# A change to a kernel

A Trainium2 kernel in raw Bass. Each change is traced through the code before it is run; then its result is given, and at the end why.

## The inputs

From the reference program:

~~~python
kernel_name = 'mk_gnn_resnorm_d2_gnn_r8_7e2000'
~~~

The reference program's inputs, by name, type and shape:

~~~text
x: float32 [12500, 256]
src: int32 [200000]
dst: int32 [200000]
edge_attr_4: float32 [200000, 4]
edge_attr_8: float32 [200000, 8]
L0_gnn_W: float32 [256, 256]
L0_gnn_att_src: float32 [4, 64]
L0_gnn_att_dst: float32 [4, 64]
L0_gnn_bias: float32 [256]
L0_gnn_skip_W: float32 [256, 256]
L1_gnn_w1_s: float32 [64, 64]
L1_gnn_w1_v: float32 [64, 64]
L1_gnn_wsc_s: float32 [64, 64]
L1_gnn_wsc_v: float32 [64, 64]
L1_gnn_w2_s: float32 [128, 64]
L1_gnn_w2_v: float32 [128, 64]
L1_gnn_fc_w1: float32 [8, 64]
L1_gnn_fc_w2: float32 [64, 64]
L1_gnn_fc_w3: float32 [64, 256]
L1_gnn_g_s: float32 [64]
L1_gnn_g_v: float32 [64]
~~~

## The kernel

This version passes the check below. Parts that the changes do not touch are left out, as marked.

~~~python
from contextlib import ExitStack
import numpy as np
import concourse.bass as bass
from concourse import mybir
F32 = mybir.dt.float32
BF16 = mybir.dt.bfloat16
I32 = mybir.dt.int32
U16 = mybir.dt.uint16
ALU = mybir.AluOpType
ACT = mybir.ActivationFunctionType
AX = mybir.AxisListType
RMAX = bass.bass_isa.ReduceOp.max
ds = bass.ds
P = 128
NO_NODE = 1 << 20
GROUP = 4
PAIR = 2
CHUNK = 7
TURN = 4
def sizes(n_nodes, n_edges):
    nb = -(-n_nodes // (P * 2 * CHUNK)) * 2 * CHUNK
    ew = -(-n_edges // P)
    t = -(-(ew + nb - 1) // P) * P
    return nb, nb * P, ew, t
def wait(eng, s, value):
    if not (isinstance(value, int) and value <= 0):
        eng.wait_ge(s, value)
def wait_apart(eng, s, value):
    if not (isinstance(value, int) and value <= 0):
        eng.wait_ge(s, value)
        eng.nop(nofuse=True)
def landed(g, slot, dmas=1):
    return dmas * (16 // TURN * g + 16 - 16 // TURN * slot)
def steps(eng, n, lead, tail, step):
    first, last = 2 * TURN, (n - lead) // TURN * TURN
    for g in range(-lead, first):
        step(g, g % TURN, lambda v: 0 <= v < n)
    with eng.Fori(first // TURN, last // TURN) as i:
        for slot in range(TURN):
            step(i * TURN + slot, slot, lambda v: True)
    for g in range(last, n + tail):
        step(g, g % TURN, lambda v: 0 <= v < n)
def kernel_body(nc, x, xT, edges_sd, window_ends, ea8, ea4, W, WT, att_src, att_dst, bias, skip_W,
                                w1_s, w1_v, wsc_s, wsc_v, w2_s, w2_v, fc_w1, fc_w2, fc_w3, g_s, g_v, out,
                                n_nodes, n_edges):
    NB, NP, EW, T = sizes(n_nodes, n_edges)
    D = x.shape[1]
    H, C = att_src.shape
    MUL = w1_s.shape[0]
    NBAS = fc_w1.shape[0]
    HW = D + H
    WR = D + 4
    OR = D + 1
    NG, NU, NC = T // GROUP, T // PAIR, T // P
    NQ = -(-NC // 4)
    SLOPE, EPS = 0.2, 1e-5
    S8, S64 = float(1 / np.sqrt(float(NBAS))), float(1 / np.sqrt(float(MUL)))
    INV_SQRT3 = 0.5773502691896258
    assert NP <= 1 << 16 and D == 256 and H * C == D and MUL == C == 64 and NBAS == 8 and NB <= P and D == 4 * MUL
    def dram(name, shape, dt):
        return nc.dram_tensor(name, shape, dt).ap()
    h_tab = dram("h_tab", [NP, HW], F32)
    w_tab = dram("w_tab", [T * P, WR], F32)
    ot_tab = dram("ot_tab", [NG, P, GROUP * P], BF16)
    src_tab = dram("src_tab", [T, P], U16)
    x1_tab = dram("x1_tab", [NP, 2 * D], F32)
    ZERO = -(-(NP + P) // (NG * 32))
    part = [dram(f"part{k}", [NG * 32 * ZERO, OR], F32) for k in range(GROUP)]
    with ExitStack() as ctx:
        def sb(name, shape, dt=F32):
            return ctx.enter_context(nc.sbuf_tensor(name, shape, dt))
        def sem(name):
            return ctx.enter_context(nc.semaphore(name))
        def sems(prefix, names):
            return [sem(f"{prefix}_{n}") for n in names.split()]
        PS = ctx.enter_context(nc.psum_tensor("PS", [P, 8, 512], F32))
# ... lines 77 to 95 left out
        BIG = NB * 3 * D // 2
        big = sb("big", [P, BIG])
        ACC = BIG - NB * HW
        TABLES = 2 * EW + 2 * T + 4 * NC * P
        assert ACC * NB >= 0 and TABLES <= NB * HW and (3 * D // 2 - HW) * NB <= ACC
        acc = big[:, ACC:].rearrange("p (b d) -> p b d", d=HW)
        y3 = big[:, :].bitcast(BF16).rearrange("p (b i d) -> p b i d", i=3, d=D)
        tables = big[:, ACC:]
        ARENA = 10400
        arena = sb("arena", [P, ARENA])
        used = {}
        def cut_of(name, where, limit, n, at=None):
            at = used.get(name, 0) if at is None else at
            used[name] = at + n
            assert used[name] <= limit, (name, used[name], limit)
            return where[:, at:at + n]
        def cut(n, new_stage=False):
            return cut_of("arena", arena, ARENA, n, 0 if new_stage else None)
        def cut_b(n, new_stage=False):
            return cut_of("arena", arena, ARENA, n, B_KEPT if new_stage else None)
        def cut_a(n, new_stage=False):
            return cut_of("big", big, ACC, n, 0 if new_stage else None)
        ends = tables[0:NB, 0:2 * EW].rearrange("p (s w) -> p s w", s=2)
        iota_t = tables[:, 2 * EW:2 * EW + T]
        stepm = tables[0:NB, 2 * EW + T:2 * EW + 2 * T]
        at = 2 * EW + 2 * T
        sd_in = tables[:, at:at + 2 * NC * P].bitcast(I32).rearrange("p (c w e) -> p c w e", c=NC, w=2)
        sd_f = tables[:, at + 2 * NC * P:at + 4 * NC * P].rearrange("p (c w e) -> p c w e", c=NC, w=2)
        src_u = tables[:, at:at + NC * P // 2].bitcast(U16).rearrange("p (c e) -> p c e", c=NC)
        x_in = cut_a(4 * CHUNK * P, True).rearrange("p (s k n) -> p s k n", s=2, k=2)
        h_out = cut_a(2 * CHUNK * HW).rearrange("p (s k d) -> p s k d", s=2, k=CHUNK)
        bounds = cut_a(2)
        cnt = cut_a(8)
        two = cut_a(33)
        b128 = cut_a(NC)
        tile_col = cut_a(NC)
        wcol = cut_a(NC).bitcast(I32)
        skw = cut(2 * D, True).rearrange("p (k n) -> p k n", k=2)
        brow = cut(D)[0:1, :]
        wm = cut(4 * P).rearrange("p (k m u) -> p k m u", k=2, m=2)
        ones = cut(P)
        pself = cut(NB * H).rearrange("p (b h) -> p b h", h=H)
        rden = cut(NB * H).rearrange("p (b h) -> p b h", h=H)
        B_KEPT = used["arena"]
        iota_n = cut(P)
        zeros = cut(ZERO * OR)[0:32, :]
        fc1 = cut(P)[0:2 * NBAS, :]
        fc2 = cut(P)
        fc3 = cut(D)
        ac3 = cut(NB * 3 * H).bitcast(BF16).rearrange("p (b i h) -> p b i h", i=3, h=2 * H)
        dloc = cut(T // 2).bitcast(BF16)
        eat = cut(TURN * 2 * P).rearrange("p (s e) -> p s e", s=TURN)
        t1, t2, h1, h2 = (cut(2 * 2 * P).rearrange("p (s e) -> p s e", s=2) for _ in range(4))
        sh = cut(TURN * GROUP * 4).rearrange("p (s k d) -> p s k d", s=TURN, k=GROUP)
        upper = cut_a(P)
        Wx = cut_a(2 * (D + 2 * H)).rearrange("p (k n) -> p k n", k=2)
        WTs = cut_a(2 * D).rearrange("p (k n) -> p k n", k=2)
        att = cut_a(4 * H).rearrange("p (k n) -> p k n", k=2)
        logits = cut_a(NB * 3 * H).rearrange("p (b h) -> p b h", h=3 * H)
        lt = cut_a(NB * 2 * H).rearrange("p (b h) -> p b h", h=2 * H)
        m_buf = cut_a(HW + (H + 1) * P)
        m_row = m_buf[:, 0:HW]
        m_val = m_buf[:, HW:HW + H * P].rearrange("p (h e) -> p h e", h=H)
        m_out = m_buf[:, HW + H * P:HW + (H + 1) * P]
        m_idx = cut_a(1).bitcast(I32)
        m_dst = cut_a(1)
        m_red = cut_a(H)
        hg = cut_a(TURN * GROUP * HW, True).rearrange("p (s k d) -> p s k d", s=TURN, k=GROUP)
        oh = cut_a(TURN * GROUP * P).rearrange("p (s k n) -> p s k n", s=TURN, k=GROUP)
        ots = cut_a(TURN * GROUP * P // 2).bitcast(BF16).rearrange("p (s k e) -> p s k e", s=TURN, k=GROUP)
        wst = cut_a(TURN * GROUP * WR).rearrange("p (s k d) -> p s k d", s=TURN, k=GROUP)
        otp = PS[:, 0, 0:GROUP * P // 2].bitcast(BF16).rearrange("p (k e) -> p k e", k=GROUP)
        sidx = cut_a(TURN * GROUP).bitcast(I32).rearrange("p (s k) -> p s k", s=TURN)
        za = cut_a(2 * GROUP * H).rearrange("p (s k h) -> p s k h", s=2, k=GROUP)
        ad = cut_a(4 * GROUP * H).rearrange("p (s k h) -> p s k h", s=2, k=GROUP)
        zb = cut_a(2 * GROUP * H).rearrange("p (s k h) -> p s k h", s=2, k=GROUP)
        b_h = cut_b(TURN * D, True).rearrange("p (s d) -> p s d", s=TURN)
        b_x = cut_b(TURN * D).rearrange("p (s d) -> p s d", s=TURN)
        b_xT = cut_b(TURN * 2 * P).rearrange("p (s k n) -> p s k n", s=TURN, k=2)
        b_v = cut_b(TURN * D).rearrange("p (s d) -> p s d", s=TURN)
        b_e = cut_b(TURN * D).rearrange("p (s d) -> p s d", s=TURN)
# ... lines 177 to 180 left out
        mv = sb("mv", [P, TURN, 4])
        wt = cut(TURN * PAIR * WR, True).rearrange("p (s k d) -> p s k d", s=TURN, k=PAIR)
        c_ot = cut(2 * GROUP * P // 2).bitcast(BF16).rearrange("p (s k e) -> p s k e", s=2, k=GROUP)
        mid = cut(2 * PAIR * 6 * MUL).rearrange("p (s k c u) -> p s k c u", s=2, k=PAIR, c=6)
# ... lines 185 to 196 left out
        Y_BANK, T_BANK, O_BANK, OT_BANK, SUM_BANK = (0, 1), (2, 3), 4, (5, 6), 7
        oT = PS[:, 5:7, :].rearrange("p b n -> p (b n)")[:, P:6 * P].rearrange("p (j e) -> p j e", j=5)
        OT_S, OT_A, OT_D = 0, 1, (3, 2, 4)
# ... lines 200 to 202 left out
        c_num = sb("c_num", [P, TURN, PAIR, 2])
        d_p = cut(TURN * GROUP * OR, True).rearrange("p (s k d) -> p s k d", s=TURN, k=GROUP)
        d_x = cut(TURN * 2 * D).rearrange("p (s d) -> p s d", s=TURN)
        d_o = cut(TURN * D).rearrange("p (s d) -> p s d", s=TURN)
# ... lines 207 to 216 left out
        s_hps, s_hev, s_sdin, s_sdf, s_sdst, s_sdp, s_sdT, s_amax, s_gmax, s_lg, s_self, s_acc0, s_dl = sems(
            "s", "hps hev sdin sdf sdst sdp sdT amax gmax lg self acc0 dl")
        (s_idx, s_oh, s_otp, s_ots, s_ad, s_z, s_p, s_msg, s_agg, s_acc, s_f1, s_t1, s_h1, s_f2, s_t2, s_h2, s_f3,
         s_wev) = sems("a", "idx oh otp ots ad z p msg agg acc f1 t1 h1 f2 t2 h2 f3 wev")
        slots = "0 1 2 3"
        s_hg, s_otst, s_ea, s_sh, s_wst = (sems(f"a_{n}", slots) for n in ("hg", "otst", "ea", "sh", "wst"))
        (s_rden, s_bt, s_bsum, s_bskip, s_bv, s_bm, s_be, s_belu, s_bs, s_bmv, s_brstd, s_bx1, s_bxp, s_bxT, s_by,
         s_bout, s_br, s_bmid, s_blo) = sems(
# ... lines 225 to 234 left out
        TAB_WINDOWS, TAB_STEPS = 5, 8
        SD_PARTS = 2
        LG_PARTS, LG_SELF = 10, 13
        HUGE, RANGE = 1e30, 60.0
        IN_RANGE = "both rows are clamped to their range where they are built"
        N_W_ATT = 2 + 2 * H
        N_W = 2 + 8 + 3 + 2 * 6 + 4
        NCH = NB // CHUNK
        xv = xT.rearrange("(k p) n -> p k n", p=P)
        x1b = x1_tab.rearrange("(b p) d -> b p d", p=P)
        def one(v, i):
            return v[ds(i, 1)].rearrange("o p d -> (o p) d")
        def when_wide(eng):
            eng.wait_ge(s_flag, 1)
            return eng.If(eng.value_load(wide[:, :], min_val=0, max_val=1) > 0)
        def numbers(eng, row, at, n, below):
            return nc.values_load_multi_w_load_instructions(row[:, ds(at, n)], engines=(eng.engine,), min_val=0,
                                                            max_val=below - 1,
                                                            skip_runtime_bounds_check_because=IN_RANGE)[1]
        @block.sync
        def _(sp):
            loads = [0]
            def load(to, what, done=s_w):
                sp.dma_start(to, what).then_inc(done, 16)
                loads[0] += 1
# ... lines 260 to 268 left out
            def load_x(c, s, before):
                wait(sp, s_hps, before)
                sp.dma_start(x_in[:, s, :, :], xv[:, :, ds(c * (CHUNK * P), CHUNK * P)]).then_inc(s_xin[s], 16)
# ... lines 272 to 283 left out
            for i in range(2):
                load(fc1[i * NBAS:(i + 1) * NBAS, i * MUL:(i + 1) * MUL], fc_w1)
                load(fc2[i * MUL:(i + 1) * MUL, i * MUL:(i + 1) * MUL], fc_w2)
                for to, of in ((0, 0), (1, 2), (2, 1), (3, 3)):
# ... lines 288 to 300 left out
            def step_a(g, s, there):
                e = (s + 3) % TURN
                if there(g + 3):
                    wait(sp, s_f1, g)
                    sp.dma_start(eat[0:2 * NBAS, e, :], one(ea8, g + 3)).then_inc(s_ea[e], 16)
                if there(g):
                    for k in range(GROUP):
# ... lines 308 to 369 left out
            def step_d(b, s, there):
                if there(b + 4):
                    wait(sp, s_dsum, b + 1)
                    for k in range(GROUP):
                        sp.dma_start(d_p[:, s, k, :], one(pb[k], b + 4)).then_inc(s_din[s], 16)
                n = (s + 2) % TURN
                if there(b + 2):
                    wait(sp, s_dz, b - 1)
                    sp.dma_start(d_x[:, n, :], one(x1b, b + 2)).then_inc(s_dx[n], 16)
# ... lines 379 to 382 left out
        def _(pool):
            g = nc.gpsimd
            g.iota(iota_n[:, :], [[1, P]], base=0, channel_multiplier=0, allow_small_or_imprecise_dtypes=True)
            g.iota(part_no[:, :], [[0, 1]], base=0, channel_multiplier=1, allow_small_or_imprecise_dtypes=True)
            g.iota(trash[:, :], [[0, 1]], base=NP, channel_multiplier=1, allow_small_or_imprecise_dtypes=True)
            g.iota(bounds[:, :], [[P, 2]], base=0, channel_multiplier=P, allow_small_or_imprecise_dtypes=True)
            g.iota(tile_col[:, :], [[P, NC]], base=0, channel_multiplier=1, allow_small_or_imprecise_dtypes=True)
            g.iota(iota_t, [[1, T]], base=0, channel_multiplier=0, allow_small_or_imprecise_dtypes=True)
            g.iota(rank_i[:, :], [[0, 1]], base=187 << 23, channel_multiplier=-(1 << 23))
            g.memset(half[:, :], -0.5).then_inc(s_iota, 1)
            pool.wait_ge(s_win, 1)
            for c in range(NC):
                pool.indirect_dma_start(sd_in[:, c, :, :].rearrange("p w e -> p (w e)"), None, edges_sd,
                                        bass.IndirectOffsetOnAxis(ap=wcol[:, c:c + 1], axis=0)
                                        ).then_inc(s_sdin, 16)
            if NB * HW > TABLES:
                g.memset(tables[:, TABLES:], 0.0).then_inc(s_acc0, 1)
            hv = h_tab.rearrange("(c k p) d -> c p k d", k=CHUNK, p=P)
            def store_h(c, s):
                wait_apart(pool, s_hev, 2 * CHUNK * (c + 1))
                pool.dma_start(hv[ds(c, 1)].rearrange("o p k d -> (o p) k d"), h_out[:, s, :, :]
                               ).then_inc(s_hst[s], 16)
# ... lines 405 to 422 left out
            def step_a(g, s, there):
                if there(g):
                    wait_apart(pool, s_idx, g + 1)
                    for k in range(GROUP):
                        wait_apart(pool, s_agg, GROUP * (g - TURN) + k + 1)
                        pool.indirect_dma_start(hg[:, s, k, :], None, h_tab,
                                                bass.IndirectOffsetOnAxis(ap=sidx[:, s, k:k + 1], axis=0)
                                                ).then_inc(s_hg[s], 16)
# ... lines 431 to 450 left out
            def step_c(u, s, there):
                if there(u):
                    wait_apart(pool, s_cix, 2 * (u + 1))
                    for k in range(PAIR):
                        q = s % 2 * PAIR + k
                        wait_apart(pool, s_ccmb, u + 1)
                        wait_apart(pool, s_add[q], 8 * u - 8 * (s % 2))
                        pool.indirect_dma_start(part[q], bass.IndirectOffsetOnAxis(ap=c_idx[:, s, k:k + 1], axis=0),
                                                o_cmb[:, s, k, :], None, compute_op=ALU.add).then_inc(s_add[q], 16)
# ... lines 460 to 477 left out
        def _(act):
# ... lines 479 to 481 left out
            def evacuate_h(c, s, stored):
                wait_apart(act, s_hst[s], stored)
                for k in range(CHUNK):
                    wait_apart(act, s_hps, CHUNK * c + k + 1)
                    a.copy(h_out[:, s, k, :], PS[:, k, 0:HW]).then_inc(s_hev, 1)
                    a.copy(logits[:, ds(c * CHUNK + k, 1), 0:2 * H].rearrange("p o j -> p (o j)"),
                           PS[:, k, D:D + 2 * H]).then_inc(s_hev, 1)
            for c in range(2):
                evacuate_h(c, c, 0)
            with act.Fori(1, NCH // 2) as i:
                for s in range(2):
                    evacuate_h(i * 2 + s, s, i * 16)
            for q in range(NQ):
                n = min(4, NC - 4 * q) * P
                act.wait_ge(s_sdp, q + 1)
                a.copy(srcF[:, q * 4 * P:q * 4 * P + n], PS[:, q % 2, 0:n]).then_inc(s_sdT, 1)
            with when_wide(act):
                act.wait_ge(s_sdT, NQ)
                with act.Fori(0, T) as t:
                    wait_apart(act, s_mdone, t + 1)
                    a.copy(m_idx[:, :], srcF[:, ds(t, 1)])
                    a.copy(m_dst[:, :], dloc[:, ds(t, 1)]).then_inc(s_mcol, 1)
            act.wait_ge(s_lg, LG_SELF)
            a.activation(pself[:, :, :], lt[:, :, 0:H], ACT.Exp).then_inc(s_self, 1)
            act.wait_ge(s_sdT, NQ)
            def sources(g, s):
                a.copy(sidx[:, s, :], srcF[:, ds(g * GROUP, GROUP)]).then_inc(s_idx, 1)
            def step_a(g, s, there):
                n, m, o = (s + 1) % TURN, (s - 1) % TURN, (s - 3) % TURN
                def radial_weights(i):
                    wait(act, s_f3, 2 * (g - 3) + i + 1)
                    for k in (2 * i, 2 * i + 1):
                        a.mul(wst[:, o, k, 0:2 * MUL], PS[:, 4 + i, k % 2 * D:k % 2 * D + 2 * MUL],
                              sh[:, o, k, 0:1]).then_inc(s_wev, 1)
                    a.copy(wst[:, o, 2 * i:2 * i + 2, 2 * MUL:D],
                           PS[:, 4 + i, :].rearrange("p (k d) -> p k d", k=2)[:, :, 2 * MUL:D]).then_inc(s_wev, 1)
                if there(g - 3):
                    wait(act, s_wst[o], landed(g - 7, o) if there(g - 7) else 0)
                    wait(act, s_sh[o], landed(g - 3, o))
                    a.copy(wst[:, o, :, D:WR], sh[:, o, :, :])
                    radial_weights(0)
                if there(g - 1):
                    wait(act, s_z, 5 * g)
                    a.activation(hg[:, m, :, D:HW], za[:, m % 2, :, :], ACT.Exp).then_inc(s_p, 1)
                if there(g - 3):
                    radial_weights(1)
                if there(g + 3):
                    sources(g + 3, (s + 3) % TURN)
                if there(g - 1):
                    wait(act, s_f2, g)
                    wait(act, s_h2, g - 2)
                    a.activation(t2[:, m % 2, :], PS[:, 7, 0:2 * P], ACT.Tanh, scale=0.5).then_inc(s_t2, 1)
                if there(g + 1):
                    wait(act, s_f1, g + 2)
                    wait(act, s_h1, g)
                    a.activation(t1[:, n % 2, :], PS[:, 6, 0:2 * P], ACT.Tanh, scale=0.5).then_inc(s_t1, 1)
                if there(g + 1):
                    wait(act, s_otp, g + 2)
                    wait(act, s_otst[n], landed(g - 3, n) if there(g - 3) else 0)
                    wait(act, s_ad, g - 2)
                    a.copy(ots[:, n, :, :], otp).then_inc(s_ots, 1)
            steps(act, NG, 3, 3, step_a)
            def step_b(b, s, there):
                m, o, n = (s - 1) % TURN, (s - 2) % TURN, (s + 1) % TURN
                if there(b + 1):
                    wait(act, s_bv, b + 2)
                    wait(act, s_bs, b - 2)
                    a.activation(b_e[:, n, :], b_v[:, n, :], ACT.Relu, scale=-1.0).then_inc(s_bm, 1)
                if there(b + 1):
                    wait(act, s_bm, b + 2)
                    a.activation(b_e[:, n, :], b_e[:, n, :], ACT.Exp, scale=-1.0).then_inc(s_be, 1)
                if there(b - 2):
                    maps = PS[:, 3 + s % 2, :].rearrange("p (j m u) -> p j m u", j=2, m=2)
                    wait(act, s_by, b - 1)
                    a.copy(y3[:, ds(b - 2, 1), 0, :].rearrange("p o (j u) -> p (o j) u", j=2), maps[:, :, 0, :])
                    a.copy(b_x1[:, o, D:].rearrange("p (j u) -> p j u", j=2), maps[:, :, 1, :]).then_inc(s_bout, 1)
                if there(b - 1):
                    wait(act, s_bxp, b)
                    wait(act, s_by, b - 2)
                    a.copy(b_x1T[:, m % 2, :, :], PS[:, 2, 0:256].rearrange("p (k n) -> p k n", k=2)).then_inc(s_bxT, 1)
                if there(b - 2):
                    wait(act, s_br, b - 1)
                    a.copy(y3[:, ds(b - 2, 1), 1, :].rearrange("p o d -> p (o d)"), b_r[:, s % 2, :]).then_inc(s_bmid, 1)
            steps(act, NB, 1, 2, step_b)
            act.wait_ge(s_blo, NB)
            for s in range(TURN):
                act.wait_ge(s_bst[s], 16 * len(range(s, NB, TURN)))
            def step_c(u, s, there):
                o = (s - 3) % TURN
                def transposed(k):
                    wait(act, s_coT, u - 1)
                    wait(act, s_cmt, PAIR * (u - 1) + k + 1)
                    a.copy(midT[:, k, :, :], PS[:, T_BANK[k], 0:3 * P].rearrange("p (c e) -> p c e", c=3)
                           ).then_inc(s_cmT, 1)
# ... lines 576 to 601 left out
            def step_d(b, s, there):
                n = (s + 1) % TURN
                if there(b + 1):
                    wait(act, s_do, b + 2)
                    wait(act, s_dms, b - 2)
                    a.activation(d_q[:, n, 0:MUL], d_o[:, n, 0:MUL], ACT.Square, scale=float(1 / np.sqrt(MUL)),
                                 accum_out=d_n[:, n, 6:7])
                    a.activation(d_q[:, n, MUL:D], d_o[:, n, MUL:D], ACT.Square, scale=float(1 / np.sqrt(3 * MUL)),
                                 accum_out=d_n[:, n, 7:8]).then_inc(s_dsq, 1)
            steps(act, NB, 1, 0, step_d)
        @block.tensor
        def _(pe):
            mm = nc.tensor.matmul
            pe.wait_ge(s_const, 1)
            pe.wait_ge(s_tab, TAB_WINDOWS)
            mm(PS[0:NB, 7, 64:65], upper[0:NB, 0:NB], cnt[0:NB, 3:4], start=True, stop=True).then_inc(s_tabp, 1)
            pe.wait_ge(s_tab, TAB_STEPS)
            for c in range(NC):
                mm(PS[:, 7, 128 + 2 * c:130 + 2 * c], stepm[:, c * P:(c + 1) * P], two[0:NB, 0:33:32],
                   start=True, stop=True)
            for c in range(-(-T // 512)):
                e = min(T, (c + 1) * 512)
                last = mm(PS[0:33, c, 0:e - c * 512], two[0:NB, :], stepm[:, c * 512:e], start=True, stop=True)
            last.then_inc(s_tabp, 1)
            pe.wait_ge(s_watt_in, 16 * N_W_ATT)
            for k in range(2):
                for m in range(2):
                    last = mm(PS[:, 6, k * 2 * H:(k + 1) * 2 * H], WTs[:, m, k * P:(k + 1) * P], att[:, m, :],
                              start=(m == 0), stop=(m == 1))
            last.then_inc(s_watt, 1)
            pe.wait_ge(s_hwatt, 1)
            pe.wait_ge(s_win, 1)
            def node_maps(c, s, arrived):
                pe.wait_ge(s_xin[s], arrived)
                for k in range(CHUNK):
                    wait(pe, s_hev, 2 * (CHUNK * (c - 1) + k + 1))
                    for j in range(2):
                        last = mm(PS[:, k, 0:D + 2 * H], x_in[:, s, j, k * P:(k + 1) * P], Wx[:, j, :],
                                  start=(j == 0), stop=(j == 1))
                    last.then_inc(s_hps, 1)
# ... lines 642 to 653 left out
                    for c in range(4 * q, min(4 * q + 4, NC)):
                        last = nc.tensor.transpose(PS[:, 2 * w + q % 2, c % 4 * P:(c % 4 + 1) * P], z[:, c, :],
                                                   ident[:, :])
                last.then_inc(s_sdp, 1)
            pe.wait_ge(s_sdT, NQ)
            pe.wait_ge(s_dl, NQ)
            with when_wide(pe):
                with pe.Fori(0, T) as t:
                    pe.wait_ge(s_mcol, t + 1)
                    nc.tensor.transpose(PS[:, 1, 0:P], m_dst[:, 0:1].to_broadcast([P, P]), ident[:, :])
                    pe.wait_ge(s_mrow, t * 16 + 16)
                    for h in range(H):
                        last = nc.tensor.transpose(PS[:, 0, h * P:(h + 1) * P],
                                                   m_row[:, D + h:D + h + 1].to_broadcast([P, P]), ident[:, :])
                    last.then_inc(s_mps, 1)
            pe.wait_ge(s_scaled, 1)
            pe.wait_ge(s_lg, LG_PARTS)
            def step_a(g, s, there):
                n, m, p, o = (s + 1) % TURN, (s - 1) % TURN, (s - 2) % TURN, (s - 3) % TURN
                def third_layer():
                    wait(pe, s_h2, g - 2)
                    wait(pe, s_wev, 6 * (g - 3))
                    for k in range(2):
                        for i in range(2):
                            last = mm(PS[:, 4 + i, k * D:(k + 1) * D],
                                      h2[i * MUL:(i + 1) * MUL, o % 2, k * P:(k + 1) * P],
                                      fc3[i * MUL:(i + 1) * MUL, :], start=True, stop=True)
                            if k == 1:
                                last.then_inc(s_f3, 1)
                def sums(k):
                    t = GROUP * (g - 2) + k
                    wait(pe, s_msg, t + 1)
                    wait(pe, s_acc, t - 1)
                    mm(PS[:, 2 + k % 2, 0:HW], oh[:, p, k, :], hg[:, p, k, :], start=True, stop=True).then_inc(s_agg, 1)
                if there(g - 2):
                    sums(0)
                    sums(1)
                if there(g - 3):
                    third_layer()
                if there(g):
                    b = numbers(pe, block_row, g * GROUP, GROUP, NB)
                if there(g - 2):
                    sums(2)
                    sums(3)
                if there(g - 1):
                    wait(pe, s_h1, g)
                    wait(pe, s_h2, g - 1)
                    mm(PS[:, 7, 0:2 * P], fc2[:, :], h1[:, m % 2, :], start=True, stop=True).then_inc(s_f2, 1)
                if there(g + 1):
                    wait(pe, s_ea[n], landed(g + 1, n))
                    wait(pe, s_h1, g + 1)
                    mm(PS[:, 6, 0:2 * P], fc1[:, :], eat[0:2 * NBAS, n, :], start=True, stop=True).then_inc(s_f1, 1)
                if there(g):
                    wait(pe, s_ots, g + 1)
                    wait(pe, s_z, 5 * (g - 1) + 1)
                    for k in range(GROUP):
                        last = mm(PS[:, 1, k * 6 * H:(k + 1) * 6 * H], ots[:, s, k, :],
                                  ac3[:, ds(b[k], 1), :, :].rearrange("p o i j -> p (o i j)"), start=True, stop=True)
                    last.then_inc(s_ad, 1)
                if there(g + 1):
                    wait(pe, s_oh, g + 2)
                    wait(pe, s_ots, g + 1)
                    for k in range(GROUP):
                        last = nc.tensor.transpose(otp[:, k, :], oh[:, n, k, :].bitcast(BF16)[:, 1::2], ident_b[:, :])
                    last.then_inc(s_otp, 1)
            steps(pe, NG, 1, 3, step_a)
            pe.wait_ge(s_acc, GROUP * NG)
            pe.wait_ge(s_wev, 6 * NG)
            def step_b(b, s, there):
                m, n = (s - 1) % TURN, (s + 2) % TURN
                if there(b - 2):
                    wait(pe, s_bxT, b - 1)
                    wait(pe, s_bout, b - 3)
                    wait(pe, s_br, b - 3)
                    for j in range(2):
                        last = mm(PS[:, 3 + n % 2, j * D:(j + 1) * D], b_x1T[:, n % 2, j, :],
                                  wm[:, j, :, :].rearrange("p m u -> p (m u)"), start=True, stop=True)
                    last.then_inc(s_by, 1)
                if there(b + 2):
                    wait(pe, s_bin[n], landed(b + 2, n, 3))
                    wait(pe, s_bv, b + 1)
                    mm(PS[:, n % 2, 0:D], b_xT[:, n, 0, :], skw[:, 0, :], start=True, stop=False)
                    mm(PS[:, n % 2, 0:D], b_xT[:, n, 1, :], skw[:, 1, :], start=False, stop=False)
                    mm(PS[:, n % 2, 0:D], ones[0:1, :], brow[:, :], start=False, stop=True).then_inc(s_bskip, 1)
                if there(b - 1):
                    wait(pe, s_bx1, 2 * b)
# ... lines 740 to 745 left out
            def step_c(u, s, there):
                n, m, o = (s + 1) % TURN, (s - 1) % TURN, (s - 3) % TURN
                def transpose_mid(k):
                    wait(pe, s_cmid, u)
                    wait(pe, s_cmT, PAIR * (u - 2) + k + 1)
                    if k == 1:
                        wait(pe, s_cos, u - 2)
                    for j in range(3):
                        last = nc.tensor.transpose(PS[:, T_BANK[k], j * P:(j + 1) * P],
                                                   mid[:, m % 2, k, 2 * j:2 * j + 2, :].rearrange("p c u -> p (c u)"),
                                                   ident[:, :])
                    last.then_inc(s_cmt, 1)
                def sum_equal():
                    wait(pe, s_cos, u - 2)
                    wait(pe, s_cov, u - 2)
                    wait(pe, s_csame, u - 2)
                    wait(pe, s_ccmb, u - 3)
                    for k in range(PAIR):
                        last = mm(PS[:, SUM_BANK, k * D:(k + 1) * D], same[:, o, k, :], o_sb[:, k, :], start=True,
                                  stop=True)
                    last.then_inc(s_csum, 1)
                def count():
                    wait(pe, s_cnum, u - 3)
                    for k in range(PAIR):
                        eq = same[:, o, k, :].bitcast(BF16)[:, 1::2]
                        mm(counts[:, k, 0:1], eq, valid[:, ds((u - 3) * PAIR + k, 1)], start=True, stop=True)
                        last = mm(counts[:, k, 1:2], eq, rank_b[:, :], start=True, stop=True)
                    last.then_inc(s_ccnt, 1)
                if there(u - 2):
                    wait(pe, s_coTsb, u - 2)
                    wait(pe, s_cnum, u - 3)
                    for row, which, chunk, n_chunks, to in ((0, 0, 0, 1, OT_S), (0, 1, 1, 1, OT_A), (MUL, 1, 1, 2, OT_D[0]),
                                                            (0, 2, 2, 1, OT_D[1])):
                        rows_used = slice(row, P if which == 0 else row + MUL)
                        for k in range(PAIR):
                            if which == 0:
                                wait(pe, s_cmT, PAIR * (u - 1))
                            last = mm(oT[k * MUL:(k + 1) * MUL, to:to + n_chunks, :].rearrange("p j e -> p (j e)"),
                                      w2m[rows_used, which, :],
                                      midT[rows_used, k, chunk:chunk + n_chunks, :].rearrange("p c e -> p (c e)"),
                                      start=True, stop=True, tile_position=(row, k * MUL))
                    last.then_inc(s_coT, 1)
                if there(u + 1):
# ... lines 789 to 792 left out
                if there(u + 1):
# ... lines 794 to 796 left out
                    for k in range(PAIR):
                        for i in (2, 1, 0):
                            last = mm(PS[:, Y_BANK[n % 2], k * D:(k + 1) * D], c_ot[:, n // 2, n % 2 * PAIR + k, :],
                                      y3[:, ds(b[k], 1), i, :].rearrange("p o d -> p (o d)"),
                                      start=(i == 2), stop=(i == 0))
                    last.then_inc(s_cy, 1)
                if there(u - 3):
                    sum_equal()
                    wait(pe, s_coTsb, u - 1 if there(u - 2) else u - 2)
                    count()
                if there(u - 2):
                    wait(pe, s_coTsb, u - 1)
                    wait(pe, s_cmT, PAIR * u if there(u - 1) else PAIR * (u - 1))
                    nc.tensor.transpose(o_s, oT_sb[:, OT_S, :], ident[:, :])
                    wait(pe, s_cov, u - 2)
                    for j, of in enumerate((OT_A,) + OT_D):
                        last = nc.tensor.transpose(PS[:, O_BANK, j * P:(j + 1) * P], oT_sb[:, of, :], ident[:, :])
                    last.then_inc(s_co, 1)
            steps(pe, NU, 1, 3, step_c)
            pe.wait_ge(s_ccmb, NU)
            def step_d(b, s, there):
                n = (s + 3) % TURN
                if there(b + 3):
                    wait(pe, s_din[n], landed(b + 3, n, GROUP))
                    wait(pe, s_do, b)
                    for k in range(GROUP):
                        last = mm(PS[:, n, 0:OR], ident[:, :], d_p[:, n, k, :], start=(k == 0), stop=(k == GROUP - 1))
                    last.then_inc(s_dsum, 1)
            steps(pe, NB, 3, 0, step_d)
        @block.vector
        def _(dve):
            v = nc.vector
            v.memset(att[:, :, :], 0.0)
            v.memset(wm[:, :, :, :], 0.0)
            for tile in (zeros, fc2, two):
                v.memset(tile[:, :], 0.0)
            v.memset(ones[:, :], 1.0)
            v.memset(fc1[:, :], 0.0).then_inc(s_zeroed, 1)
            dve.wait_ge(s_iota, 1)
            v.tensor_scalar(ident[:, :], iota_n[:, :], part_no[:, 0:1], None, ALU.is_equal)
            v.tensor_scalar(ident_b[:, :], iota_n[:, :], part_no[:, 0:1], None, ALU.is_equal)
            v.tensor_copy(rank_b[:, :], rank)
            v.tensor_scalar(rank_top[:, :], rank, 2.5, None, ALU.mult)
            v.tensor_scalar(upper[:, :], iota_n[:, :], part_no[:, 0:1], None, ALU.is_gt).then_inc(s_const, 1)
            tab = [0]
            def link(ins):
                tab[0] += 1
                ins.then_inc(s_tab, 1)
                dve.wait_ge(s_tab, tab[0])
            dve.wait_ge(s_ends, 16)
            link(v.tensor_copy(ends, ends.bitcast(I32)))
            for col, which, bound in ((0, 1, 0), (1, 0, 1), (2, 1, 1)):
                link(v.tensor_scalar(stepm[:, 0:EW], ends[:, which, :], bounds[0:NB, bound:bound + 1], None,
                                     ALU.is_lt, ALU.add, accum_out=cnt[0:NB, col:col + 1]))
            link(v.tensor_scalar(cnt[0:NB, 3:4], cnt[0:NB, 1:2], cnt[0:NB, 0:1], 0.0, ALU.subtract, ALU.max))
            dve.wait_ge(s_tabp, 1)
            link(v.tensor_tensor(cnt[0:NB, 4:5], PS[0:NB, 7, 64:65], cnt[0:NB, 3:4], ALU.add))
            link(v.tensor_tensor(cnt[0:NB, 5:6], cnt[0:NB, 2:3], cnt[0:NB, 0:1], ALU.subtract))
            v.memset(two[:, 0:1], 1.0)
            v.tensor_tensor(two[0:NB, 32:33], cnt[0:NB, 5:6], cnt[0:NB, 3:4], ALU.subtract)
            link(v.tensor_scalar(stepm, iota_t[0:NB, :], cnt[0:NB, 4:5], None, ALU.is_ge))
            dve.wait_ge(s_tabp, 2)
            flat = PS[:, 0:4, :].rearrange("p b n -> p (b n)")[:, 0:T]
            v.tensor_scalar(block_row, flat[0:1, :], float(NB - 1), 0.0, ALU.min, ALU.max)
            link(v.tensor_tensor(iota_t[32:33, :], flat[32:33, :], iota_t[32:33, :], ALU.add))
            v.tensor_scalar(window_row, iota_t[32:33, :], float(EW - 1), 0.0, ALU.min, ALU.max)
            cols = PS[:, 7, 128:128 + 2 * NC].rearrange("p (c j) -> p c j", j=2)
            v.tensor_scalar(b128[:, :], cols[:, :, 0], float(P), None, ALU.mult)
            link(v.tensor_tensor(tile_col[:, :], cols[:, :, 1], tile_col[:, :], ALU.add))
            v.tensor_scalar(wcol[:, :], tile_col[:, :], float(EW - 1), None, ALU.min).then_inc(s_win, 1)
            dve.wait_ge(s_win, 1)
            v.memset(tables[:, 0:2 * EW + 2 * T], 0.0).then_inc(s_acc0, 1)
# ... lines 869 to 871 left out
            v.tensor_scalar(fc2[:, :], fc2[:, :], S64 / 2, None, ALU.mult)
            v.tensor_scalar(fc1[:, :], fc1[:, :], S8, None, ALU.mult)
            v.tensor_scalar(w2m[MUL:P, 0, :], w2m[MUL:P, 0, :], INV_SQRT3, None, ALU.mult).then_inc(s_scaled, 1)
            dve.wait_ge(s_sdin, 16 * NC)
# ... lines 876 to 885 left out
            def link_lg(ins):
                lg[0] += 1
                ins.then_inc(s_lg, 1)
                dve.wait_ge(s_lg, lg[0])
            def leaky(to, z):
                return v.scalar_tensor_tensor(to, z, SLOPE, z, ALU.mult, ALU.max)
# ... lines 892 to 927 left out
            link_lg(v.tensor_tensor(lt[:, :, :], logits[:, :, H:], ac3[:, :, 0, :], ALU.subtract))
            link_lg(v.tensor_copy(ac3[:, :, 1, :], lt[:, :, :]))
            link_lg(v.tensor_tensor(ac3[:, :, 2, :], lt[:, :, :], ac3[:, :, 1, :], ALU.subtract))
            assert lg[0] == LG_PARTS
            link_lg(v.tensor_tensor(lt[:, :, 0:H], a_src, logits[:, :, H:2 * H], ALU.add))
            link_lg(leaky(lt[:, :, 0:H], lt[:, :, 0:H]))
            link_lg(v.tensor_tensor(lt[:, :, 0:H], lt[:, :, 0:H], top, ALU.subtract))
            assert lg[0] == LG_SELF
            dve.wait_ge(s_dl, NQ)
            v.tensor_scalar(valid[:, :], dloc[:, :], 0.0, None, ALU.is_ge).then_inc(s_dl, 1)
            dve.wait_ge(s_dl, NQ + 1)
            v.scalar_tensor_tensor(valid[:, :], dloc[:, :], float(P), valid[:, :], ALU.is_lt, ALU.mult).then_inc(s_dl, 1)
            for s in range(2):
                dve.wait_ge(s_hst[s], 16 * (NCH // 2))
            dve.wait_ge(s_acc0, 4 if NB * HW > TABLES else 3)
            def step_a(g, s, there):
                n, m, o = (s + 2) % TURN, (s - 1) % TURN, (s - 2) % TURN
                def half_silu(to, t, z):
                    return v.scalar_tensor_tensor(to, t, 1.0, z, ALU.add, ALU.mult)
                def message(k):
                    x = hg[:, o, k, 0:D].rearrange("p (h c) -> p h c", h=H)
                    v.tensor_tensor(x, x, hg[:, o, k, D:HW].rearrange("p (h o) -> p h o", o=1).to_broadcast([P, H, C]),
                                    ALU.mult).then_inc(s_msg, 1)
                def add_up(k):
                    t = GROUP * (g - 2) + k
                    wait(dve, s_agg, t + 1)
                    wait(dve, s_acc, t)
                    x = acc[:, ds(b[k], 1), :].rearrange("p o d -> p (o d)")
                    v.tensor_tensor(x, x, PS[:, 2 + k % 2, 0:HW], ALU.add).then_inc(s_acc, 1)
                if there(g - 2):
                    wait(dve, s_p, g - 1)
                    message(0)
                    message(1)
                    message(2)
                    b = numbers(dve, block_row, (g - 2) * GROUP, GROUP, NB)
                if there(g - 1):
                    wait(dve, s_ad, g)
                    v.tensor_reduce(ad[:, m % 2, :, :],
                                    PS[:, 1, 0:GROUP * 6 * H].rearrange("p (k i j) -> p k j i", k=GROUP, i=3),
                                    AX.X, ALU.add).then_inc(s_z, 1)
                if there(g):
                    wait(dve, s_t1, g + 1)
                    wait(dve, s_f2, g - 1)
                    half_silu(h1[:, s % 2, :], t1[:, s % 2, :], PS[:, 6, 0:2 * P]).then_inc(s_h1, 1)
                if there(g - 1):
                    wait(dve, s_hg[m], landed(g - 1, m, GROUP))
                    wait(dve, s_z, 5 * g - 4)
                    v.tensor_tensor(za[:, m % 2, :, :], hg[:, m, :, D:HW], ad[:, m % 2, :, 0:H], ALU.add).then_inc(s_z, 1)
                if there(g - 2):
                    add_up(0)
                if there(g - 1):
                    wait(dve, s_z, 5 * g - 3)
                    leaky(zb[:, m % 2, :, :], za[:, m % 2, :, :]).then_inc(s_z, 1)
                if there(g - 2):
                    message(3)
                if there(g - 1):
                    wait(dve, s_z, 5 * g - 2)
                    v.tensor_tensor(za[:, m % 2, :, :], zb[:, m % 2, :, :], ad[:, m % 2, :, H:], ALU.subtract
                                    ).then_inc(s_z, 1)
                if there(g - 2):
                    add_up(1)
                    wait(dve, s_t2, g - 1)
                    wait(dve, s_f3, 2 * (g - 3))
                    half_silu(h2[:, o % 2, :], t2[:, o % 2, :], PS[:, 7, 0:2 * P]).then_inc(s_h2, 1)
                    add_up(2)
                if there(g - 1):
                    wait(dve, s_z, 5 * g - 1)
                    v.tensor_scalar(za[:, m % 2, :, :], za[:, m % 2, :, :], 0.0, None, ALU.min).then_inc(s_z, 1)
                if there(g - 2):
                    add_up(3)
                if there(g + 2):
                    wait(dve, s_agg, GROUP * (g - 1))
                    v.tensor_tensor(oh[:, n, :, :],
                                    iota_n[:, :].rearrange("p (o n) -> p o n", o=1).to_broadcast([P, GROUP, P]),
                                    dloc[:, ds((g + 2) * GROUP, GROUP)].rearrange("p (k o) -> p k o", o=1
                                                                                  ).to_broadcast([P, GROUP, P]),
                                    ALU.is_equal).then_inc(s_oh, 1)
            steps(dve, NG, 2, 2, step_a)
            dve.wait_ge(s_acc, T)
            dve.wait_ge(s_self, 1)
            v.tensor_tensor(rden[:, :, :], acc[:, :, D:HW], pself[:, :, :], ALU.add).then_inc(s_rden, 1)
            dve.wait_ge(s_rden, 1)
            v.reciprocal(rden[:, :, :], rden[:, :, :]).then_inc(s_rden, 1)
            dve.wait_ge(s_rden, 2)
            def mean_and_variance(s, b, done):
                wait_apart(dve, done, 3 * b + 1)
                v.bn_aggr(mv[:, s, 0:2], stat[:, s, :]).then_inc(done, 1)
            def variance_plus_eps(s, b, done):
                wait(dve, done, 3 * b + 2)
                v.tensor_scalar(mv[:, s, 2:3], mv[:, s, 1:2], EPS, None, ALU.add).then_inc(done, 1)
            def normalized(to, of, s):
                return v.tensor_scalar(to, of, mv[:, s, 0:1], mv[:, s, 3:4], ALU.subtract, ALU.mult)
            def step_b(b, s, there):
                n, m = (s + 1) % TURN, (s - 1) % TURN
                if there(b + 1):
                    hs4 = b_h[:, n, :].rearrange("p (h c) -> p h c", h=H)
                    wait_apart(dve, s_bt, 2 * (b + 2))
                    v.tensor_tensor(hs4, hs4, rden[:, ds(b + 1, 1), :].rearrange("p o (h c) -> p (o h) c", c=1
                                                                                 ).to_broadcast([P, H, C]),
                                    ALU.mult).then_inc(s_bsum, 1)
                if there(b):
                    wait(dve, s_be, b + 1)
                    v.scalar_tensor_tensor(b_e[:, s, :], b_e[:, s, :], -1.0, b_x[:, s, :], ALU.add, ALU.add
# ... lines 1031 to 1072 left out
                    def spread(z):
                        return z.rearrange("p k (o u) -> p k o u", o=1).to_broadcast([P, PAIR, 3, MUL])
# ... lines 1075 to 1159 left out
_WEIGHTS = ["bias", "skip_W", "w1_s", "w1_v", "wsc_s", "wsc_v", "w2_s", "w2_v", "fc_w1", "fc_w2", "fc_w3", "g_s", "g_v"]
def kernel(**inputs):
# ... lines 1162 to 1192 left out
    aps = {k: nc.dram_tensor(f"in_{k}", v.shape, mybir.dt.from_np(v.dtype), kind="ExternalInput").ap()
           for k, v in arrays.items()}
    out = nc.dram_tensor("out", [np_, x.shape[1]], F32, kind="ExternalOutput").ap()
# ... lines 1196 to 1199 left out
~~~

## The check

Each version is built for the chip and then run in the instruction-level simulator with its race detector on. The run must end, and the outputs must be finite and agree with the reference within bounds. A version can fail by a data race, a semaphore race, a deadlock, NaN or inf, wrong values, a read of memory that it has not written, or a refusal by the build. The simulator fills memory that was never written with NaN and refuses most reads of bytes that still belong to an earlier tile.

## Change 1, to the kernel above

~~~diff
--- before.py
+++ after.py
@@ -139,7 +139,7 @@
         B_KEPT = used["arena"]
         iota_n = cut(P)
         zeros = cut(ZERO * OR)[0:32, :]
-        fc1 = cut(P)[0:2 * NBAS, :]
+        fc1 = cut(P)
         fc2 = cut(P)
         fc3 = cut(D)
         ac3 = cut(NB * 3 * H).bitcast(BF16).rearrange("p (b i h) -> p b i h", i=3, h=2 * H)
@@ -520,13 +520,7 @@
                     wait(act, s_sh[o], landed(g - 3, o))
                     a.copy(wst[:, o, :, D:WR], sh[:, o, :, :])
                     radial_weights(0)
-                if there(g - 1):
-                    wait(act, s_z, 5 * g)
-                    a.activation(hg[:, m, :, D:HW], za[:, m % 2, :, :], ACT.Exp).then_inc(s_p, 1)
-                if there(g - 3):
                     radial_weights(1)
-                if there(g + 3):
-                    sources(g + 3, (s + 3) % TURN)
                 if there(g - 1):
                     wait(act, s_f2, g)
                     wait(act, s_h2, g - 2)
@@ -535,6 +529,11 @@
                     wait(act, s_f1, g + 2)
                     wait(act, s_h1, g)
                     a.activation(t1[:, n % 2, :], PS[:, 6, 0:2 * P], ACT.Tanh, scale=0.5).then_inc(s_t1, 1)
+                if there(g - 1):
+                    wait(act, s_z, 5 * g)
+                    a.activation(hg[:, m, :, D:HW], za[:, m % 2, :, :], ACT.Exp).then_inc(s_p, 1)
+                if there(g + 3):
+                    sources(g + 3, (s + 3) % TURN)
                 if there(g + 1):
                     wait(act, s_otp, g + 2)
                     wait(act, s_otst[n], landed(g - 3, n) if there(g - 3) else 0)
@@ -685,24 +684,24 @@
                     wait(pe, s_msg, t + 1)
                     wait(pe, s_acc, t - 1)
                     mm(PS[:, 2 + k % 2, 0:HW], oh[:, p, k, :], hg[:, p, k, :], start=True, stop=True).then_inc(s_agg, 1)
+                if there(g - 3):
+                    third_layer()
                 if there(g - 2):
                     sums(0)
                     sums(1)
-                if there(g - 3):
-                    third_layer()
                 if there(g):
                     b = numbers(pe, block_row, g * GROUP, GROUP, NB)
-                if there(g - 2):
-                    sums(2)
-                    sums(3)
                 if there(g - 1):
                     wait(pe, s_h1, g)
                     wait(pe, s_h2, g - 1)
                     mm(PS[:, 7, 0:2 * P], fc2[:, :], h1[:, m % 2, :], start=True, stop=True).then_inc(s_f2, 1)
+                if there(g - 2):
+                    sums(2)
+                    sums(3)
                 if there(g + 1):
                     wait(pe, s_ea[n], landed(g + 1, n))
                     wait(pe, s_h1, g + 1)
-                    mm(PS[:, 6, 0:2 * P], fc1[:, :], eat[0:2 * NBAS, n, :], start=True, stop=True).then_inc(s_f1, 1)
+                    mm(PS[:, 6, 0:2 * P], fc1[:, :], eat[:, n, :], start=True, stop=True).then_inc(s_f1, 1)
                 if there(g):
                     wait(pe, s_ots, g + 1)
                     wait(pe, s_z, 5 * (g - 1) + 1)
@@ -831,6 +830,7 @@
             for tile in (zeros, fc2, two):
                 v.memset(tile[:, :], 0.0)
             v.memset(ones[:, :], 1.0)
+            v.memset(eat[:, :, :], 0.0)
             v.memset(fc1[:, :], 0.0).then_inc(s_zeroed, 1)
             dve.wait_ge(s_iota, 1)
             v.tensor_scalar(ident[:, :], iota_n[:, :], part_no[:, 0:1], None, ALU.is_equal)
@@ -959,40 +959,41 @@
                     message(0)
                     message(1)
                     message(2)
+                    message(3)
                     b = numbers(dve, block_row, (g - 2) * GROUP, GROUP, NB)
                 if there(g - 1):
                     wait(dve, s_ad, g)
                     v.tensor_reduce(ad[:, m % 2, :, :],
                                     PS[:, 1, 0:GROUP * 6 * H].rearrange("p (k i j) -> p k j i", k=GROUP, i=3),
                                     AX.X, ALU.add).then_inc(s_z, 1)
-                if there(g):
-                    wait(dve, s_t1, g + 1)
-                    wait(dve, s_f2, g - 1)
-                    half_silu(h1[:, s % 2, :], t1[:, s % 2, :], PS[:, 6, 0:2 * P]).then_inc(s_h1, 1)
+                if there(g - 2):
+                    add_up(0)
                 if there(g - 1):
                     wait(dve, s_hg[m], landed(g - 1, m, GROUP))
                     wait(dve, s_z, 5 * g - 4)
                     v.tensor_tensor(za[:, m % 2, :, :], hg[:, m, :, D:HW], ad[:, m % 2, :, 0:H], ALU.add).then_inc(s_z, 1)
                 if there(g - 2):
-                    add_up(0)
+                    add_up(1)
                 if there(g - 1):
                     wait(dve, s_z, 5 * g - 3)
                     leaky(zb[:, m % 2, :, :], za[:, m % 2, :, :]).then_inc(s_z, 1)
                 if there(g - 2):
-                    message(3)
+                    wait(dve, s_t2, g - 1)
+                    wait(dve, s_f3, 2 * (g - 3))
+                    half_silu(h2[:, o % 2, :], t2[:, o % 2, :], PS[:, 7, 0:2 * P]).then_inc(s_h2, 1)
                 if there(g - 1):
                     wait(dve, s_z, 5 * g - 2)
                     v.tensor_tensor(za[:, m % 2, :, :], zb[:, m % 2, :, :], ad[:, m % 2, :, H:], ALU.subtract
                                     ).then_inc(s_z, 1)
                 if there(g - 2):
-                    add_up(1)
-                    wait(dve, s_t2, g - 1)
-                    wait(dve, s_f3, 2 * (g - 3))
-                    half_silu(h2[:, o % 2, :], t2[:, o % 2, :], PS[:, 7, 0:2 * P]).then_inc(s_h2, 1)
                     add_up(2)
                 if there(g - 1):
                     wait(dve, s_z, 5 * g - 1)
                     v.tensor_scalar(za[:, m % 2, :, :], za[:, m % 2, :, :], 0.0, None, ALU.min).then_inc(s_z, 1)
+                if there(g):
+                    wait(dve, s_t1, g + 1)
+                    wait(dve, s_f2, g - 1)
+                    half_silu(h1[:, s % 2, :], t1[:, s % 2, :], PS[:, 6, 0:2 * P]).then_inc(s_h1, 1)
                 if there(g - 2):
                     add_up(3)
                 if there(g + 2):
~~~

### Trace

1. The hunks, in order:
 - `fc1` grows from 16 rows to all 128; its column count is unchanged.
 - ACT `step_a`: `radial_weights(1)` now follows `radial_weights(0)`; the exp (`s_z` to `s_p`) and `sources` (`sidx`, `s_idx`) move behind both Tanh calls.
 - PE `step_a`: `third_layer` (banks 4, 5) goes before `sums(0)`; the `fc2` product (bank 7, `s_f2`) goes before `sums(2)`; the `fc1` product contracts over 128 rows of `eat`.
 - DVE start: `v.memset(eat[:, :, :], 0.0)`.
 - DVE `step_a`: `message(3)` moves up, `add_up(0)` and `add_up(1)` move up, `h2` moves before z4, and `h1` moves behind z5.

2. Shapes of the wide product. `fc1` is [128,128], `eat[:, n, :]` is [128,256], and the output is `PS[:, 6, 0:256]`, 1 KiB of one bank. K is 128 on both sides and both are fp32. `cut(P)` takes the same columns as before, so no space grows.

3. Who writes rows 16–127? For `fc1`, `v.memset(fc1[:, :], 0.0)` now covers them, and scaling by `S8` keeps zero. For `eat`, the new memset does; the DMA writes only `eat[0:2 * NBAS, e, :]`. The extra products are 0·0, so values hold.

4. Can the DMA into `eat` overtake the memset? The memset stands directly before the `fc1` memset that carries `s_zeroed`. The Trainium skill gives VectorE a strict FIFO queue. SP loads `fc1` before `step_a`, and that load needs the zeroed `fc1`; its wait is in left-out lines. PE is covered separately by `pe.wait_ge(s_const, 1)`, raised later by DVE.

5. Does PE's earlier `fc2` product close a cycle? At trip g it waits `s_h1 >= g` (previous DVE trip) and `s_h2 >= g-1`, which is `h2` of g-2 in the same DVE trip. In front of that `h2`, DVE needs of this PE trip only `add_up(0)` and `add_up(1)`, fed by `sums(0)` and `sums(1)`, which PE issues earlier. At g=5: `s_agg` 13 and 14 come first, then `s_h2` reaches 4, then `fc2` runs, then `sums(2)`, then `add_up(2)`. The order is acyclic.

6. Does the late `h1` starve PE? The `fc1` product at g waits `s_h1 >= g+1`. DVE reaches that after `add_up(2)`, fed by `sums(2)`, which precedes `fc1` on PE. `h1` also needs `s_t1 >= g+1` from ACT trip g-1 and `s_f2 >= g-1` from PE trip g-1. It closes.

7. ACT order. Both radial halves need `s_f3` up to 2(g-2), from `third_layer` of the same trip; that needs `s_h2 >= g-2` (DVE trip g-1) and `s_wev >= 6(g-3)` (ACT trip g-1). t2 needs the `fc2` product of this trip, t1 its `fc1` product; neither needs ACT trip g. The exp needs `s_z >= 5g`, after `add_up(2)`. `ots` needs `s_otp >= g+2`, whose inputs are `oh` of g+1 and `ots` of g. DVE trip g+1 then waits for this exp.

8. First trips. At g=-1 `fc1` and the transpose run, then t1 and `ots` for group 0. At g=0 `h1` runs, then `fc1` of group 1. At g=1, z needs `s_ad >= 1` and the gather of group 0, whose `sidx` came at g=-3. At the tail g=NG+2 `third_layer` and the radial halves remain; at NG+1 `add_up(3)` still ends the sums, behind `h2`.

9. Did moves drop protection?
 - `sources(g+3)` rewrites the slot of group g-1; the exp's `s_z >= 5g` still precedes it, and z2 waited for that gather.
 - z chain: z4 waits 5g-2 and z5 waits 5g-1, in unchanged sequence.
 - `za` of g-1 is reused at DVE trip g+2, behind `s_p >= g+1`.
 - `message(3)` sits behind `s_p >= g-1`, and every sum still waits `s_msg`.

10. PSUM. Bank 7: the next `fc2` waits for `h2`, which waits for t2. Bank 6: `fc1` waits for `h1`, which waits for t1. Banks 4 and 5: `s_wev` covers both reads before rewriting, and each `s_f3` follows its bank's last product. Banks 2 and 3: `wait(pe, s_acc, t - 1)` stays. `h1` and `h2` halves keep `s_f2 >= g-1` and `s_f3 >= 2(g-3)`. No collision appears.

11. Parts of SP `step_a` are left out; the printed waits there and in Pool's `step_a`, `s_f1 >= g`, `s_idx >= g+1` and `s_agg`, ask only for earlier trips. No fault is found. The riskiest access is the `eat` memset against its DMA, closed by `s_zeroed` on the following memset. A pass is forecast, the left-out waits being the residual doubt.

Verdict before the run: it passes the check (chance of passing: 90 in 100).

### Result

The version passed the check.

## Why change 1 passed

A near version failed with a data race:

~~~text
RaceCondition: Single-core race (core 0)
WRITE(big) without proper synchronization with prior op READ(big) that updates a_hg_0 to 16, but this WRITE only waited on a_hg_0 >= 0.
Prior Instruction I-1377 :  PL DMACopy out=[dt.float32@big_set:[[37632, 128], [1, 260]]] in=[dt.float32@h_tab_set:[[260, 12544], [1, 260]], dt.int32@big_set+11392:[[37632, 128], [1, 1]], R[Pool_last_index_1375]] queue=qPoolDynamic mode=Copy oob_is_err=True cce_op=AluOpType.bypass single_packet=False ant_dge_precooked=False  update:S[a_hg_0]+=16
Current Instruction I-2652 : ACT TensorCopy out=[dt.int32@big_set+11392:[[37632, 128], [1, 4]]] in=[dt.float32@srcF_set+16:[[1664, 128], [1, 4]]]  update:S[a_idx]++1
~~~

From that version to this one:

~~~diff
--- before.py
+++ after.py
@@ -522,6 +522,4 @@
                     radial_weights(0)
                     radial_weights(1)
-                if there(g + 3):
-                    sources(g + 3, (s + 3) % TURN)
                 if there(g - 1):
                     wait(act, s_f2, g)
@@ -535,4 +533,6 @@
                     wait(act, s_z, 5 * g)
                     a.activation(hg[:, m, :, D:HW], za[:, m % 2, :, :], ACT.Exp).then_inc(s_p, 1)
+                if there(g + 3):
+                    sources(g + 3, (s + 3) % TURN)
                 if there(g + 1):
                     wait(act, s_otp, g + 2)
~~~

The weakest place was the index buffer `sidx`. Its slot for group g+3 is `(s + 3) % TURN`, the slot of group g-1. The copy `a.copy(sidx[:, s, :], srcF[:, ds(g * GROUP, GROUP)])` therefore overwrites offsets that Pool's gathers of group g-1 read. `sources` has no wait of its own.

One line that keeps it right is `wait(act, s_z, 5 * g)`, just before the exp. The count 5g includes the second increment of trip g, the `za` add, which stands behind `wait(dve, s_hg[m], landed(g - 1, m, GROUP))`. So ACT learns through DVE that all four gathers of group g-1 have landed.

In the near version `sources` stood behind `radial_weights(1)` and ahead of that wait. The message shows it: the prior instruction is a Pool gather reading `big_set+11392`, updating `a_hg_0`; the current one is the ACT TensorCopy writing `big_set+11392`, having "only waited on a_hg_0 >= 0". Its input `srcF_set+16` is group 4, so g=1: slot 0, last read by group 0. The deciding rule, that the completion of a read by another engine or by its DMA must reach the writer through a wait, is the race detector's, and the message shows it for this pair. The other moved pieces keep their `s_agg`, `s_acc`, `s_f2`, `s_f3` and `s_wev` waits.

On a chip. No chip run of this version is shown, and a pass in the simulator leaves that open.

The trace in hindsight. The forecast was right. Step 9 decided it: the exp's `s_z >= 5g` precedes `sources(g+3)`, and the `za` add behind that count waited for the gather. The near version's race confirms this.

Step 5's numbers at g=5 hold on recount: `add_up(0)` waits t + 1 with t = 4·3 = 12, so 13 and 14 hold, and `s_h2` reaching 4 = g-1 holds. 

Step 4 rested on left-out SP lines for the wait on `s_zeroed`, and step 11 on left-out SP lines; the pass settles both for the simulator only.

To carry over. When an unguarded buffer refill is moved within an engine's stream, find which earlier wait on that engine implied its old readers had finished, and check that the refill still stands behind it.
